# A change to a kernel

A Trainium2 kernel in Tile for eight cores. Each change is traced through the code before it is run; then its result is given, and at the end why.

## The inputs

From the reference program:

~~~python
kernel_name = 'mk_sandwich_d1_jaxref_r8_712bd5'
~~~

The reference program's inputs, by name, type and shape, before any split over the cores:

~~~text
L0_attn_feature: bfloat16 [4, 1024, 128]
L0_attn_wq_w: bfloat16 [128, 128]
L0_attn_wq_b: bfloat16 [128]
L0_attn_w2_w: bfloat16 [128]
L0_attn_w2_b: bfloat16 [1]
L0_attn_ln_g: bfloat16 [128]
L0_attn_ln_b: bfloat16 [128]
L0_ffn_Wq: bfloat16 [128, 128]
L0_ffn_bq: bfloat16 [128]
L0_ffn_Wk: bfloat16 [128, 128]
L0_ffn_bk: bfloat16 [128]
L0_ffn_Wv: bfloat16 [128, 128]
L0_ffn_bv: bfloat16 [128]
L0_ffn_Wo: bfloat16 [128, 128]
L0_ffn_bo: bfloat16 [128]
L0_ffn_Wg: bfloat16 [128, 8]
L0_ffn_bg: bfloat16 [8]
L0_ffn_W1: bfloat16 [8, 128, 512]
L0_ffn_b1: bfloat16 [8, 512]
L0_ffn_W2: bfloat16 [8, 512, 128]
L0_ffn_b2: bfloat16 [8, 128]
L0_ffn_g1: bfloat16 [128]
L0_ffn_be1: bfloat16 [128]
L0_ffn_g2: bfloat16 [128]
L0_ffn_be2: bfloat16 [128]
~~~

## The kernel

This version passes the check below.

~~~python
import ml_dtypes
import numpy as np
from concourse import bass, mybir
F32 = mybir.dt.float32
BF = mybir.dt.bfloat16
AF = mybir.ActivationFunctionType
ALU = mybir.AluOpType
AX = mybir.AxisListType
EPS = 1e-5
LA = 24
NQ = 64 + LA
def input_shard_spec():
    return {"L0_attn_feature": (("core_a", "core_b"), None, None)}
def _bf(a):
    return np.ascontiguousarray(a).astype(ml_dtypes.bfloat16)
def _consts(nc):
    c = {}
    p = np.arange(128)[:, None]
    cc = np.arange(NQ)[None]
    parts = {}
    parts["ident"] = np.eye(128, dtype=np.float32)
    parts["maskc"] = np.where((p < cc + 64) & (p >= cc), 0.0, -1e30).astype(np.float32)
    flag = np.zeros((128, 64 + NQ), np.float32)
    flag[0, 64:] = 1.0
    parts["flag"] = flag
    onehot = np.zeros((128, 129), np.float32)
    onehot[0, 128] = 1.0
    parts["onehot"] = onehot
    hm = np.zeros((128, 16), np.float32)
    for h in range(16):
        hm[h * 8:h * 8 + 8, h] = 1.0
    parts["hm"] = hm
    perm = np.zeros((128, 128), np.float32)
    for m in range(128):
        perm[m ^ 4, m] = 1.0
    parts["perm"] = perm
    c["at"], o = {}, 0
    for k, v in parts.items():
        c["at"][k] = (o, o + v.shape[1])
        o += v.shape[1]
    c["n"] = o
    c["blob"] = nc.inline_tensor(_bf(np.concatenate(list(parts.values()), 1)), name="cblob")
    inv = 1.0 / 10000.0 ** (np.arange(0, 8, 2, dtype=np.float32) / 8)
    t = np.arange(1024, dtype=np.float32)
    fr = t[:, None] * inv[None]
    emb = np.concatenate([fr, fr], -1)
    sgn = np.array([-1, -1, -1, -1, 1, 1, 1, 1], np.float32)
    cosT = np.tile(np.cos(emb).T, (16, 1))
    sinT = np.tile((np.sin(emb) * sgn).T, (16, 1))
    dm = np.zeros((128, 16, 128), np.float32)
    for h in range(16):
        for j in range(8):
            dm[h * 8 + j, h, h * 8 + j] = 1.0
    c["dm"] = nc.inline_tensor(_bf(dm), name="cdm")
    c["rope"] = nc.inline_tensor(np.stack([cosT, sinT], 1).astype(np.float32), name="crope")
    return c
class Op:
    __slots__ = ("eng", "cost", "emit", "deps", "slot", "phase", "first")
    def __init__(self, eng, cost, emit, deps=(), first=0):
        self.eng, self.cost, self.emit, self.deps, self.first = eng, cost, emit, list(deps), first
        self.slot = self.phase = None
OFF = {
    ("pe1", "dve"): 0, ("pe2", "dve"): 1, ("pe1", "act"): 1, ("pe2", "act"): 1,
    ("dve", "pe1"): 1, ("dve", "pe2"): 1, ("act", "pe1"): 1, ("act", "pe2"): 1,
    ("act", "dve"): 0, ("dve", "act"): 1, ("pool", "dve"): 1, ("pool", "pe1"): 1, ("pool", "pe2"): 1,
    ("pool", "act"): 1, ("dve", "pool"): 0, ("act", "pool"): 0, ("pe1", "pe2"): 0, ("pe2", "pe1"): 1,
}
class Planner:
    def __init__(self, nchain, caps, tailcaps):
        self.n, self.caps, self.tail = nchain, caps, tailcaps
        self.used = {}
        self.lists = {}
        self.res = {}
        self.maxslot = nchain - 1
    def cap(self, slot, ph):
        return (self.caps if slot < self.n else self.tail)[ph]
    def find(self, op, lo, over, phases):
        best = None
        for ph in phases:
            s = max(lo, op.first + (1 if ph == "pe1" and op.first > 0 else 0))
            for d in op.deps:
                s = max(s, d.slot + OFF.get((d.phase, ph), 0))
            while True:
                u = self.used.get((s, ph), 0) + over.get((s, ph), 0)
                if u == 0 or u + op.cost <= self.cap(s, ph):
                    break
                s += 1
            if best is None or s < best[0]:
                best = (s, ph)
        return best
    def group(self, ops, resource=None, limit=2, phases=("pe1", "pe2")):
        lo = 0
        while True:
            over = {}
            for k, o in enumerate(ops):
                ph = phases if o.eng == "pe" else (o.eng,)
                o.slot, o.phase = self.find(o, lo if k == 0 else 0, over, ph)
                over[(o.slot, o.phase)] = over.get((o.slot, o.phase), 0) + o.cost
            if resource is None:
                break
            rng = range(ops[0].slot + (1 if ops[0].phase == "pe2" else 0), ops[-1].slot + 1)
            if all(self.res.get((resource, t), 0) < limit for t in rng):
                for t in rng:
                    self.res[(resource, t)] = self.res.get((resource, t), 0) + 1
                break
            lo = ops[0].slot + 1
        for o in ops:
            key = (o.slot, o.phase)
            self.used[key] = self.used.get(key, 0) + o.cost
            self.lists.setdefault(key, []).append(o)
            self.maxslot = max(self.maxslot, o.slot)
        return ops
    def emit(self, slot, ph):
        for op in self.lists.get((slot, ph), ()):
            op.emit()
def kernel(tc, ins, outs):
    nc = tc.nc
    out = outs[0]
    C = _consts(nc)
    pid = nc.partition_id()
    half = pid % 2
    A = lambda k: ins["L0_attn_" + k]
    Fi = lambda k: ins["L0_ffn_" + k]
    V, G, S_, T_ = nc.vector, nc.gpsimd, nc.scalar, nc.tensor
    cp = tc.tile_pool(name="const", bufs=1)
    const = cp.__enter__()
    def ct(shape, dt, name):
        return const.tile(shape, dt, name=name)
    xt = ct([128, 8, 128], BF, "xt")
    xsrc = A("feature")[0, :, :].rearrange("(t p) d -> p t d", p=128)
    nc.sync.dma_start(out=xt[:, 0:2, :], in_=xsrc[:, 0:2, :])
    wq = ct([128, 128], BF, "wq")
    nc.scalar.dma_start(out=wq[:], in_=A("wq_w")[:, :])
    colq = ct([128, 2], BF, "colq")
    nc.sync.dma_start(out=colq[:, 0:1], in_=A("wq_b")[:].rearrange("(d o) -> d o", o=1))
    nc.scalar.dma_start(out=colq[:, 1:2], in_=A("w2_w")[:].rearrange("(d o) -> d o", o=1))
    blob = ct([128, C["n"]], BF, "blob")
    nc.gpsimd.dma_start(out=blob[:], in_=C["blob"][:, :])
    nc.sync.dma_start(out=xt[:, 2:8, :], in_=xsrc[:, 2:8, :])
    nc.scalar.preload_act_table_set("natural_log_exp_and_others")
    cb = {k: blob[:, a:b] for k, (a, b) in C["at"].items()}
    ident, maskc, flag, onehot, hm, perm = (cb[k] for k in ("ident", "maskc", "flag", "onehot", "hm", "perm"))
    W = {}
    for nm in ("Wq", "Wk", "Wv", "Wo"):
        W[nm] = ct([128, 128], BF, nm)
        nc.sync.dma_start(out=W[nm][:], in_=Fi(nm)[:, :])
    rows = ct([64, 128], BF, "rows")
    G.memset(rows[:], 0.0)
    for i, v in enumerate([Fi("bq"), Fi("bk"), Fi("bv")]):
        nc.sync.dma_start(out=rows[i:i + 1, :], in_=v[:].rearrange("(o d) -> o d", o=1))
    nc.sync.dma_start(out=rows[32:64, :], in_=Fi("b1")[:, :].rearrange("e (f p) -> (e f) p", p=128))
    rope = ct([128, 2, 1024], F32, "rope")
    nc.sync.dma_start(out=rope[:], in_=C["rope"][:, :, :])
    bc = {}
    for nm, v in [("lng", A("ln_g")), ("lnb", A("ln_b")), ("bo", Fi("bo")), ("g1", Fi("g1")), ("be1", Fi("be1")),
                  ("g2", Fi("g2")), ("be2", Fi("be2"))]:
        t = ct([128, 128], BF, "bc_" + nm)
        nc.sync.dma_start(out=t[:], in_=v[:].partition_broadcast(128))
        bc[nm] = t
    bgb = ct([128, 8], BF, "bgb")
    nc.sync.dma_start(out=bgb[:], in_=Fi("bg")[:].partition_broadcast(128))
    wg = ct([128, 8], BF, "wg")
    nc.sync.dma_start(out=wg[:], in_=Fi("Wg")[:, :])
    b2 = ct([8, 128], BF, "b2")
    nc.sync.dma_start(out=b2[:], in_=Fi("b2")[:, :])
    w1 = ct([128, 8, 512], BF, "w1")
    w2 = ct([128, 8, 4, 128], BF, "w2")
    for e in range(8):
        nc.sync.dma_start(out=w1[:, e, :], in_=Fi("W1")[e, :, :])
        nc.sync.dma_start(out=w2[:, e, :, :], in_=Fi("W2")[e, :, :].rearrange("(f p) d -> p f d", p=128))
    seq = [(64, 0)] * 4
    a = 64
    while a < 1024:
        s = 16 if a < 256 else 24
        seq.append((a, s))
        a += s
    NS = len(seq)
    UT = ct([128, 1024 + 128], BF, "UT")
    QT = ct([128, 1024 + 128], BF, "QT")
    KT = [ct([128, 129], BF, "KT%d" % i) for i in range(2)]
    Eb = [ct([128, 64 + NQ], BF, "Eb%d" % i) for i in range(2)]
    rd = ct([128, NS + 1], F32, "rd")
    G.memset(UT[:, 64:256], 0.0)
    for k in KT:
        G.memset(k[:, 128:129], 1.0)
    G.memset(KT[0][64:128, 0:128], 0.0)
    G.memset(rd[:, 0:1], 1.0)
    for e in Eb:
        G.tensor_copy(e[:, 0:64], ident[:, 0:64])
    G.memset(UT[:, 256:], 0.0)
    G.memset(QT[:, 1024:], 0.0)
    epst = ct([128, 1], F32, "epst")
    V.memset(epst[:], EPS)
    onet = ct([128, 1], F32, "onet")
    V.memset(onet[:], 1.0)
    dm = ct([128, 16, 128], BF, "dm")
    nc.gpsimd.dma_start(out=dm[:], in_=C["dm"][:, :, :])
    nhalf = ct([128, 8], F32, "nhalf")
    G.memset(nhalf[:], -0.5)
    ftok = ct([128, 8, 128], BF, "ftok")
    uT = ct([128, 1024], BF, "uT")
    x2 = ct([128, 8, 128], F32, "x2")
    ut = ct([128, 8, 128], BF, "ut")
    kT = ct([128, 1024], BF, "kT")
    Vaug = ct([128, 8, 16, 9], BF, "Vaug")
    G.memset(Vaug[:], 1.0)
    Qm = ct([128, 4, 16, 128], BF, "Qm")
    Oacc = ct([128, 4, 16, 9], F32, "Oacc")
    uTo = ct([128, 4, 128], BF, "uTo")
    x2o = ct([128, 4, 128], F32, "x2o")
    uo = ct([128, 4, 128], BF, "uo")
    ropeo = ct([128, 2, 512], F32, "ropeo")
    x1 = ct([128, 4, 128], F32, "x1")
    x1T = ct([128, 512], BF, "x1T")
    x1Tf = ct([128, 512], F32, "x1Tf")
    qf = ct([128, 2], F32, "qf")
    cols = ct([128, 64], F32, "cols")
    colb = ct([128, 64], BF, "colb")
    bsw = ct([128, 2], F32, "bsw")
    hmf = ct([128, 16], F32, "hmf")
    identf = ct([128, 128], F32, "identf")
    bos = ct([128, 128], F32, "bos")
    ubo = ct([128, 4, 128], F32, "ubo")
    wk_cm = tc.tile_pool(name="work", bufs=1)
    work = wk_cm.__enter__()
    psA = tc.tile_pool(name="psA", bufs=1, space=bass.MemoryType.PSUM)
    pa = psA.__enter__()
    ms_cm = tc.manual_schedule()
    ms_cm.__enter__()
    def misc(shape, dt):
        return pa.tile(shape, dt, name="misc", tag="misc", bufs=2)
    def rstd_act(dst, var):
        S_.activation(dst, var, AF.Ln, bias=epst[:])
        S_.activation(dst, dst, AF.Exp, scale=-0.5)
    def rstd_pool(dst, var, n):
        G.tensor_scalar(dst, var, EPS, None, ALU.add)
        G.tensor_tensor(dst, dst, nhalf[:, 0:n], ALU.pow)
    stx = work.tile([128, 8, 6], F32, name="stx")
    mvx = work.tile([128, 8, 2], F32, name="mvx")
    rsx = work.tile([128, 8], F32, name="rsx")
    fTt = [work.tile([128, 128], BF, name="fTt%d" % i) for i in range(8)]
    V.tensor_copy(qf[:], colq[:])
    def f_norm(t):
        V.tensor_scalar(ftok[:, t, :], xt[:, t, :], mvx[:, t, 0:1], rsx[:, t:t + 1], ALU.subtract, ALU.mult)
    def f_stats(t):
        V.bn_stats(stx[:, t, :], xt[:, t, :])
        V.bn_aggr(mvx[:, t, :], stx[:, t, :])
    f_stats(0)
    f_stats(1)
    rstd_act(rsx[:, 0:2], mvx[:, 0:2, 1])
    f_norm(0)
    f_norm(1)
    V.tensor_copy(KT[0][0:64, 0:128], ftok[0:64, 0, :])
    tps = []
    for t in range(2):
        tp = misc([128, 128], BF)
        T_.transpose(tp[:], ftok[:, t, :], ident)
        tps.append(tp)
    for t in range(2):
        S_.copy(fTt[t][:], tps[t][:])
    V.tensor_copy(UT[:, 0:64], tps[0][:, 0:64])
    for t in range(2):
        qp = misc([128, 128], F32)
        T_.matmul(qp[:], lhsT=wq[:], rhs=fTt[t][:], start=True, stop=True)
        V.tensor_scalar(QT[:, t * 128:(t + 1) * 128], qp[:], qf[:, 0:1], qf[:, 1:2], ALU.add, ALU.mult)
    P = Planner(NS, dict(pe1=430, pe2=430, act=960, dve=600, pool=1100),
                dict(pe1=600, pe2=600, act=960, dve=1000, pool=1000))
    op = lambda *a_, **k_: P.group([Op(*a_, **k_)])[0]
    def pe_misc(cost, mk, deps, readers, first=0):
        box = {}
        def em():
            box["t"] = mk()
        ops = [Op("pe", cost, em, deps, first=first)]
        for eng, c, fn in readers:
            ops.append(Op(eng, c, (lambda fn=fn: fn(box["t"])), [ops[0], ops[-1]]))
        return P.group(ops, "misc")[1:]
    def setup():
        def mk():
            t = misc([128, 64], BF)
            T_.transpose(t[:], rows[:], ident[0:64, 0:64])
            return t
        def rdr(t):
            V.tensor_copy(cols[:], t[:])
            V.tensor_copy(colb[:], cols[:])
        c_ = pe_misc(60, mk, [], [("dve", 250, rdr)])[-1]
        def mk2():
            t = misc([128, 2], F32)
            T_.matmul(t[:], lhsT=perm, rhs=colb[:, 0:2], start=True, stop=True)
            return t
        b_ = pe_misc(60, mk2, [c_], [("dve", 70, lambda t: V.tensor_copy(bsw[:], t[:]))])[-1]
        h_ = op("pool", 300, lambda: G.tensor_copy(hmf[:], hm))
        def swp():
            for nm in ("Wq", "Wk"):
                src = W[nm][:].rearrange("p (h s j) -> p h s j", h=16, s=2)
                G.tensor_copy(Wsw[nm][:, :, 0, :], src[:, :, 1, :])
                G.tensor_copy(Wsw[nm][:, :, 1, :], src[:, :, 0, :])
        s_ = op("pool", 700, swp)
        def ro():
            for j in range(2):
                G.tensor_copy(ropeo[:, j, :].rearrange("p (i c) -> p i c", i=4).unsqueeze(2),
                              rope[:, j, :].rearrange("p (i h c) -> p i h c", i=4, h=2)[:, :, H, :])
        r_ = op("pool", 1100, ro)
        op("pool", 250, lambda: G.tensor_copy(identf[:], ident))
        bvb = ct([128, 128], BF, "bvb")
        v_ = op("pool", 500, lambda: G.tensor_scalar(bvb[:], ident, 0.0, cols[:, 2:3], ALU.mult, ALU.add), [c_])
        def mk3():
            t = misc([128, 128], F32)
            T_.matmul(t[:], lhsT=bvb[:], rhs=W["Wo"][:], start=True, stop=True)
            return t
        pe_misc(107, mk3, [v_], [("dve", 202, lambda t: V.tensor_tensor(bos[:], t[:], bc["bo"][:], ALU.add))])
        return c_, b_, h_, s_, r_
    H = bass.ds(half, 1)
    Wsw = {nm: ct([128, 16, 2, 4], BF, nm + "sw") for nm in ("Wq", "Wk")}
    def front(t):
        s_ = op("dve", 277, lambda: f_stats(t))
        p_ = op("act", 310, lambda: rstd_act(rsx[:, t:t + 1], mvx[:, t, 1:2]), [s_])
        n_ = op("dve", 223, lambda: f_norm(t), [p_])
        def mk():
            tp = misc([128, 128], BF)
            T_.transpose(tp[:], ftok[:, t, :], ident)
            return tp
        c_ = pe_misc(107, mk, [n_], [("act", 158, lambda tp: S_.copy(fTt[t][:], tp[:]))])[-1]
        def mk2():
            qp = misc([128, 128], F32)
            T_.matmul(qp[:], lhsT=wq[:], rhs=fTt[t][:], start=True, stop=True)
            return qp
        pe_misc(107, mk2, [c_], [("dve", 320, lambda qp: V.tensor_scalar(
            QT[:, t * 128:(t + 1) * 128], qp[:], qf[:, 0:1], qf[:, 1:2], ALU.add, ALU.mult))])
    kdone, vdone, qmdone = {}, {}, {}
    x2done, utdone = {}, {}
    def ln_ops(src, dst, tag, dep, fused=None, eng="dve"):
        st = work.tile([128, 6], F32, name="st" + tag)
        mv = work.tile([128, 2], F32, name="mv" + tag)
        rs = work.tile([128, 1], F32, name="rs" + tag)
        def f():
            V.bn_stats(st[:], src)
            V.bn_aggr(mv[:], st[:])
        a_ = op("dve", 277, f, dep)
        b_ = op("act", 310, lambda: rstd_act(rs[:], mv[:, 1:2]), [a_])
        e = {"dve": V, "pool": G}[eng]
        return op(eng, 260 if eng == "dve" else 492,
                  lambda: e.tensor_scalar(dst, src, mv[:, 0:1], rs[:], ALU.subtract, ALU.mult), [b_])
    def post(t, first, setup_ops):
        c_, b_, h_, sw_, ro_ = setup_ops
        th = work.tile([128, 128], F32, name="th%d" % t)
        y = work.tile([128, 128], F32, name="y%d" % t)
        o1 = work.tile([128, 128], F32, name="o1%d" % t)
        def mk():
            tp = misc([128, 128], BF)
            T_.transpose(tp[:], UT[:, t * 128:(t + 1) * 128], ident)
            return tp
        r = pe_misc(107, mk, [], [("act", 158, lambda tp: S_.activation(th[:], tp[:], AF.Exp, scale=-2.0))], first=first)[-1]
        def sig():
            S_.activation(th[:], th[:], AF.Ln, bias=onet[:])
            S_.activation(th[:], th[:], AF.Exp, scale=-1.0)
        r = op("act", 500, sig, [r])
        d = op("dve", 202, lambda: V.scalar_tensor_tensor(y[:], th[:], 2.0, ftok[:, t, :], ALU.mult, ALU.mult), [r])
        d = ln_ops(y[:], y[:], "a%d" % t, [d])
        def aff():
            G.tensor_mul(o1[:], y[:], bc["lng"][:])
            G.tensor_add(o1[:], o1[:], bc["lnb"][:])
        d = op("pool", 800, aff, [d])
        d = ln_ops(o1[:], o1[:], "b%d" % t, [d])
        d = op("pool", 390, lambda: G.tensor_add(x2[:, t, :], o1[:], xt[:, t, :]), [d])
        x2done[t] = d
        d = ln_ops(x2[:, t, :], ut[:, t, :], "c%d" % t, [d])
        utdone[t] = d
        def mk2():
            tp = misc([128, 128], BF)
            T_.transpose(tp[:], ut[:, t, :], ident)
            return tp
        d = pe_misc(107, mk2, [d], [("act", 158, lambda tp: S_.copy(uT[:, t * 128:(t + 1) * 128], tp[:]))])[-1]
        ud = d
        sl = slice(t * 128, (t + 1) * 128)
        t1 = work.tile([128, 128], F32, name="t1%d" % t)
        t2 = work.tile([128, 128], F32, name="t2%d" % t)
        def mk3():
            p = misc([128, 2, 128], F32)
            T_.matmul(p[:, 0, :], lhsT=W["Wk"][:], rhs=uT[:, sl], start=True, stop=True)
            T_.matmul(p[:, 1, :], lhsT=Wsw["Wk"][:].rearrange("p a b c -> p (a b c)"), rhs=uT[:, sl], start=True, stop=True)
            return p
        r = pe_misc(214, mk3, [ud, b_, sw_], [
            ("dve", 263, lambda p: V.scalar_tensor_tensor(t1[:], p[:, 0, :], cols[:, 1:2], rope[:, 0, sl], ALU.add, ALU.mult)),
            ("dve", 263, lambda p: V.scalar_tensor_tensor(t2[:], p[:, 1, :], bsw[:, 1:2], rope[:, 1, sl], ALU.add, ALU.mult))])
        kdone[t] = op("pool", 409, lambda: G.tensor_add(kT[:, sl], t1[:], t2[:]), r)
        def mk4():
            p = misc([128, 128], F32)
            T_.matmul(p[:], lhsT=uT[:, sl], rhs=W["Wv"][:], start=True, stop=True)
            return p
        vdone[t] = pe_misc(107, mk4, [ud], [("act", 158, lambda p: S_.copy(
            Vaug[:, t, :, 0:8], p[:].rearrange("p (h j) -> p h j", h=16)))])[-1]
        if t % 2 == 1:
            i = t // 2
            osl = slice(i * 128, (i + 1) * 128)
            g_ = op("pool", 230, lambda: G.tensor_copy(
                uTo[:, i, :].unsqueeze(1), uT[:].rearrange("p (i h c) -> p i h c", i=4, h=2)[:, i, H, :]), [ud])
            q1 = work.tile([128, 128], F32, name="q1%d" % t)
            q2 = work.tile([128, 128], F32, name="q2%d" % t)
            qb = work.tile([128, 128], BF, name="qb%d" % t)
            def mk5():
                p = misc([128, 2, 128], F32)
                T_.matmul(p[:, 0, :], lhsT=W["Wq"][:], rhs=uTo[:, i, :], start=True, stop=True)
                T_.matmul(p[:, 1, :], lhsT=Wsw["Wq"][:].rearrange("p a b c -> p (a b c)"), rhs=uTo[:, i, :], start=True, stop=True)
                return p
            r = pe_misc(214, mk5, [g_, ro_], [
                ("dve", 263, lambda p: V.scalar_tensor_tensor(q1[:], p[:, 0, :], cols[:, 0:1], ropeo[:, 0, osl], ALU.add, ALU.mult)),
                ("dve", 263, lambda p: V.scalar_tensor_tensor(q2[:], p[:, 1, :], bsw[:, 0:1], ropeo[:, 1, osl], ALU.add, ALU.mult))])
            d = op("pool", 409, lambda: G.tensor_add(qb[:], q1[:], q2[:]), r)
            ds_ = []
            for r4 in range(4):
                def mk6(r4=r4):
                    p = misc([128, 4, 128], F32)
                    for c in range(4):
                        T_.matmul(p[:, c, :], lhsT=dm[:, 4 * r4 + c, :], rhs=qb[:], start=True, stop=True)
                    return p
                if i == 3 and r4 % 2:
                    ds_.append(pe_misc(230, mk6, [d], [("dve", 598, lambda p, r4=r4: V.tensor_copy(Qm[:, i, 4 * r4:4 * r4 + 4, :], p[:]))])[-1])
                else:
                    ds_.append(pe_misc(230, mk6, [d], [("act", 478, lambda p, r4=r4: S_.copy(Qm[:, i, 4 * r4:4 * r4 + 4, :], p[:]))])[-1])
            qmdone[i] = ds_
            def own():
                G.tensor_copy(x2o[:, i, :].unsqueeze(1), x2[:].rearrange("p (i h) c -> p i h c", i=4)[:, i, H, :])
                G.tensor_copy(uo[:, i, :].unsqueeze(1), ut[:].rearrange("p (i h) c -> p i h c", i=4)[:, i, H, :])
                G.tensor_add(ubo[:, i, :], uo[:, i, :], bos[:])
            op("pool", 850, own, [utdone[t], x2done[t]])
    st_ = dict(units=[], evac=None)
    SC = float(1.0 / np.sqrt(8.0))
    def job(i, kts, firstjob):
        box = {}
        order = [(kt, r) for kt in kts for r in range(4)]
        n = len(order)
        lastav = None
        for x, (kt, r) in enumerate(order):
            ub_ = {}
            def s_em(kt=kt, r=r, ub_=ub_):
                ub_["s"] = pa.tile([128, 512], F32, name="su", tag="su", bufs=2)
                T_.matmul(ub_["s"][:], lhsT=kT[:, kt * 128:(kt + 1) * 128],
                          rhs=Qm[:, i, 4 * r:4 * r + 4, :].rearrange("p h c -> p (h c)"), start=True, stop=True)
            so = Op("pe", 215, s_em, [kdone[kt], vdone[kt], qmdone[i][r]])
            def e_em(ub_=ub_):
                ub_["e"] = work.tile([128, 512], BF, name="eu", tag="eu", bufs=6)
                S_.activation(ub_["e"][:], ub_["s"][:], AF.Exp, scale=SC)
            eo = Op("act", 478, e_em, [so])
            P.group([so, eo], "su", phases=("pe2",))
            def av_em(kt=kt, r=r, ub_=ub_, x=x):
                if x == 0:
                    box["acc"] = pa.tile([128, 16, 9], F32, name="acc", tag="acc", bufs=1)
                for c in range(4):
                    h = 4 * r + c
                    T_.matmul(box["acc"][:, h, :], lhsT=ub_["e"][:, c * 128:(c + 1) * 128], rhs=Vaug[:, kt, h, :],
                              start=(x == 0 and c == 0), stop=(x >= n - 4), skip_group_check=True)
            deps = [eo]
            if x == 0 and st_["evac"] is not None:
                deps.append(st_["evac"])
            if lastav is not None:
                deps.append(lastav)
            lastav = op("pe", 110, av_em, deps)
        def ev():
            if firstjob:
                V.tensor_copy(Oacc[:, i, :, :], box["acc"][:])
            else:
                V.tensor_tensor(Oacc[:, i, :, :], box["acc"][:], Oacc[:, i, :, :], ALU.add)
        st_["evac"] = op("dve", 220, ev, [lastav])
        return st_["evac"]
    x1done = {}
    def after(i, dep):
        rdn = work.tile([128, 16], F32, name="rdn%d" % i)
        on = work.tile([128, 16, 8], BF, name="on%d" % i)
        onT = work.tile([128, 128], BF, name="onT%d" % i)
        def nrm():
            V.reciprocal(rdn[:], Oacc[:, i, :, 8])
            V.tensor_tensor(on[:], Oacc[:, i, :, 0:8], rdn[:].unsqueeze(2).to_broadcast([128, 16, 8]), ALU.mult)
        d = op("dve", 450, nrm, [dep])
        def mk():
            tp = misc([128, 128], BF)
            T_.transpose(tp[:], on[:].rearrange("p h j -> p (h j)"), ident)
            return tp
        d = pe_misc(107, mk, [d], [("dve", 131, lambda tp: V.tensor_copy(onT[:], tp[:]))])[-1]
        def mk2():
            p = misc([128, 128], F32)
            T_.matmul(p[:], lhsT=onT[:], rhs=W["Wo"][:], start=True, stop=True)
            return p
        d = pe_misc(107, mk2, [d], [("dve", 202, lambda p: V.tensor_tensor(x1[:, i, :], p[:], ubo[:, i, :], ALU.add))])[-1]
        d = ln_ops(x1[:, i, :], x1[:, i, :], "d%d" % i, [d])
        def aff():
            G.tensor_mul(x1[:, i, :], x1[:, i, :], bc["g1"][:])
            G.tensor_add(x1[:, i, :], x1[:, i, :], bc["be1"][:])
        d = op("pool", 800, aff, [d])
        def mk3():
            p = misc([128, 128], F32)
            T_.transpose(p[:], x1[:, i, :], identf[:])
            return p
        sl = slice(i * 128, (i + 1) * 128)
        def rdr(p):
            V.tensor_copy(x1T[:, sl], p[:])
            V.tensor_copy(x1Tf[:, sl], p[:])
        x1done[i] = pe_misc(400, mk3, [d], [("dve", 400, rdr)])[-1]
    for t in (2, 3):
        front(t)
    so_ = setup()
    for t in range(4, 8):
        front(t)
    firsts = []
    for t in range(8):
        c_ = [k for k, (a_, s_) in enumerate(seq) if a_ >= 128 * (t + 1)]
        firsts.append(c_[0] if c_ else NS)
    seen = [False] * 4
    def jobs(i, kts):
        e = job(i, kts, not seen[i])
        seen[i] = True
        return e
    for t in range(8):
        post(t, firsts[t], so_)
    jobs(0, [0, 1])
    jobs(0, [2, 3])
    jobs(1, [0, 1, 2, 3])
    jobs(0, [4, 5])
    jobs(1, [4, 5])
    jobs(2, [0, 1, 2, 3, 4, 5])
    after(0, jobs(0, [6, 7]))
    after(1, jobs(1, [6, 7]))
    after(2, jobs(2, [6, 7]))
    after(3, jobs(3, list(range(8))))
    def chain_s(k):
        a_, s_ = seq[k]
        T_.matmul(spb[k][:], lhsT=UT[:, a_ - 64:a_ + 64], rhs=QT[:, a_:a_ + NQ], start=False, stop=True)
    def pre_s(k):
        spb[k] = pa.tile([128, NQ], F32, name="sp", tag="sp", bufs=1)
        T_.matmul(spb[k][:], lhsT=ident, rhs=maskc, start=True, stop=False)
    def pre_v(k):
        s_ = seq[k][1]
        vpb[k] = pa.tile([128, 129], F32, name="vp", tag="vp", bufs=1)
        T_.matmul(vpb[k][:], lhsT=flag[:, s_:s_ + 128], rhs=onehot, start=True, stop=False)
    spb, vpb = {}, {}
    pre_s(0)
    chain_s(0)
    pre_v(0)
    for k, (a, s) in enumerate(seq):
        E, K, Kn = Eb[k % 2], KT[k % 2], KT[(k + 1) % 2]
        S_.activation(E[:, 64:], spb[k][:], AF.Exp, scale=rd[:, k:k + 1])
        vt = pa.tile([128, LA + NQ], F32, name="vt", tag="vt", bufs=1)
        T_.matmul(vt[:], lhsT=K[:, 0:128], rhs=E[:, 64 - LA:], start=True, stop=True)
        T_.matmul(vpb[k][:], lhsT=E[:, s:s + 128], rhs=K[:], start=False, stop=True)
        V.tensor_copy(UT[:, a - LA:a + NQ], vt[:])
        V.reciprocal(rd[:, k + 1:k + 2], vpb[k][:, 128:129])
        V.tensor_scalar(Kn[:, 0:128], vpb[k][:, 0:128], rd[:, k + 1:k + 2], None, ALU.mult)
        if k + 1 < NS:
            pre_s(k + 1)
        P.emit(k, "pe1")
        if k + 1 < NS:
            chain_s(k + 1)
        P.emit(k, "act")
        P.emit(k, "pe2")
        if k + 1 < NS:
            pre_v(k + 1)
        P.emit(k, "dve")
        P.emit(k, "pool")
    off = 1024 - seq[-1][1] - seq[-1][0]
    vt = pa.tile([128, LA + NQ], F32, name="vt", tag="vt", bufs=1)
    p0 = 64 + 1024 - (seq[-1][0] + seq[-1][1])
    T_.matmul(vt[:, 0:LA], lhsT=KT[NS % 2][:, 0:128], rhs=ident[:, p0 - LA:p0], start=True, stop=True)
    V.tensor_copy(UT[:, 1024 - LA:1024], vt[:, 0:LA])
    for k in range(NS, P.maxslot + 1):
        for ph in ("pe1", "act", "pe2", "dve", "pool"):
            P.emit(k, ph)
    ms_cm.__exit__(None, None, None)
    psA.__exit__(None, None, None)
    psC = tc.tile_pool(name="psC", bufs=1, space=bass.MemoryType.PSUM)
    pc = psC.__enter__()
    wgf = ct([128, 8], F32, "wgf")
    V.tensor_copy(wgf[:], wg[:])
    bgf = ct([128, 8], F32, "bgf")
    V.tensor_copy(bgf[:], bgb[:])
    lg = ct([128, 4, 8], F32, "lg")
    lp = pc.tile([128, 4, 8], F32, name="lp", tag="y", bufs=2)
    for i in range(4):
        T_.matmul(lp[:, i, :], lhsT=x1Tf[:, i * 128:(i + 1) * 128], rhs=wgf[:], start=True, stop=True)
        V.tensor_tensor(lg[:, i, :], lp[:, i, :], bgf[:], ALU.add)
    m8 = ct([128, 4, 8], F32, "m8")
    nm1 = ct([128, 4], F32, "nm1")
    ex = ct([128, 4, 8], F32, "ex")
    comb = ct([128, 4, 8], F32, "comb")
    sm = ct([128, 4], F32, "sm")
    for i in range(4):
        V.max(m8[:, i, :], lg[:, i, :])
    V.tensor_scalar(nm1[:], m8[:, :, 0], -1.0, None, ALU.mult)
    for i in range(4):
        S_.activation(ex[:, i, :], lg[:, i, :], AF.Exp, bias=nm1[:, i:i + 1])
        V.scalar_tensor_tensor(comb[:, i, :], lg[:, i, :], m8[:, i, 1:2], ex[:, i, :], ALU.is_ge, ALU.mult)
    V.tensor_reduce(sm[:], comb[:], AX.X, ALU.add)
    V.reciprocal(sm[:], sm[:])
    for i in range(4):
        V.tensor_scalar(comb[:, i, :], comb[:, i, :], sm[:, i:i + 1], None, ALU.mult)
    combb = ct([128, 4, 8], BF, "combb")
    V.tensor_copy(combb[:], comb[:])
    cT = pc.tile([8, 512], BF, name="cT", tag="y", bufs=2)
    for i in range(4):
        T_.transpose(cT[:, i * 128:(i + 1) * 128], combb[:, i, :], ident)
    cTs = ct([8, 512], BF, "cTs")
    V.tensor_copy(cTs[:], cT[:])
    ac = ct([128, 4, 128], F32, "ac")
    yb = pc.tile([128, 4, 128], F32, name="yb", tag="y", bufs=2)
    for i in range(4):
        T_.matmul(yb[:, i, :], lhsT=cTs[:, i * 128:(i + 1) * 128], rhs=b2[:], start=True, stop=True)
    V.tensor_tensor(ac[:], yb[:], x1[:], ALU.add)
    for e in range(8):
        hs = work.tile([128, 4, 512], BF, name="hs", bufs=2)
        for f in range(4):
            hp = pc.tile([128, 512], F32, name="hp", tag="h", bufs=4)
            T_.matmul(hp[:], lhsT=w1[:, e, f * 128:(f + 1) * 128], rhs=x1T[:], start=True, stop=True)
            S_.activation(hs[:, f, :], hp[:], AF.Gelu, bias=cols[:, 32 + e * 4 + f:33 + e * 4 + f])
        yp = pc.tile([128, 4, 128], F32, name="yp", tag="y", bufs=2)
        for i in range(4):
            for f in range(4):
                T_.matmul(yp[:, i, :], lhsT=hs[:, f, i * 128:(i + 1) * 128], rhs=w2[:, e, f, :], start=(f == 0), stop=(f == 3))
        for i in range(4):
            V.scalar_tensor_tensor(ac[:, i, :], yp[:, i, :], comb[:, i, e:e + 1], ac[:, i, :], ALU.mult, ALU.add)
    def stats4(src, tag):
        st = work.tile([128, 4, 6], F32, name="st" + tag)
        mv = work.tile([128, 4, 2], F32, name="mv" + tag)
        rs = work.tile([128, 4], F32, name="rs" + tag)
        for i in range(4):
            V.bn_stats(st[:, i, :], src[:, i, :])
            V.bn_aggr(mv[:, i, :], st[:, i, :])
        rstd_pool(rs[:], mv[:, :, 1], 4)
        return mv, rs
    mv, rs = stats4(ac, "e")
    for i in range(4):
        V.tensor_scalar(ac[:, i, :], ac[:, i, :], mv[:, i, 0:1], rs[:, i:i + 1], ALU.subtract, ALU.mult)
        G.tensor_mul(ac[:, i, :], ac[:, i, :], bc["g2"][:])
        G.tensor_add(ac[:, i, :], ac[:, i, :], bc["be2"][:])
    mv, rs = stats4(ac, "f")
    mine = ct([128, 512], BF, "mine")
    for i in range(4):
        V.tensor_scalar(ac[:, i, :], ac[:, i, :], mv[:, i, 0:1], rs[:, i:i + 1], ALU.subtract, ALU.mult)
        G.tensor_add(mine[:, i * 128:(i + 1) * 128], ac[:, i, :], x2o[:, i, :])
    every = ct([128, 8, 512], BF, "every")
    with tc.collective(replica_groups=[list(range(8))], shared_outs=[every[:]], sems=1) as cc:
        (recv,) = cc.sems
        cc.remote_dma_broadcast_einops(every[:], mine[:], remote_sem=recv, repeat="R p f -> S p R f")
        cc.wait_inc(recv, 16, acquire=[every[:]])
    for r in range(8):
        dst = out[r // 2, :, :].rearrange("(i h p) d -> h p i d", h=2, p=128)[r % 2]
        (nc.sync if r % 2 else nc.scalar).dma_start(out=dst, in_=every[:, r, :].rearrange("p (i d) -> p i d", i=4))
    psC.__exit__(None, None, None)
    wk_cm.__exit__(None, None, None)
    cp.__exit__(None, None, None)
~~~

## The check

Each version is built for the chip and then run in the instruction-level simulator with its race detector on. The run must end, and the outputs must be finite and agree with the reference within bounds. A version can fail by a data race, a semaphore race, a deadlock, NaN or inf, wrong values, a read of memory that it has not written, or a refusal by the build. The simulator fills memory that was never written with NaN and refuses most reads of bytes that still belong to an earlier tile. Tile gives a tile its slot at its first write; tiles of one tag take their slots in the order in which the code first writes them, while other ready work may be reordered; a deadlock over slots is found when the kernel is built.

## Change 1, to the kernel above

~~~diff
--- before.py
+++ after.py
@@ -9,6 +9,8 @@
 EPS = 1e-5
 LA = 24
 NQ = 64 + LA
+TOL = 0.03
+DLO, DHI = 1e-25, 1e30
 def input_shard_spec():
     return {"L0_attn_feature": (("core_a", "core_b"), None, None)}
 def _bf(a):
@@ -113,6 +115,12 @@
     def emit(self, slot, ph):
         for op in self.lists.get((slot, ph), ()):
             op.emit()
+class Direct:
+    def group(self, ops, *a, **k):
+        for o in ops:
+            o.slot, o.phase = 0, o.eng
+            o.emit()
+        return ops
 def kernel(tc, ins, outs):
     nc = tc.nc
     out = outs[0]
@@ -191,6 +199,8 @@
     G.memset(QT[:, 1024:], 0.0)
     epst = ct([128, 1], F32, "epst")
     V.memset(epst[:], EPS)
+    onesb = ct([128, 1], BF, "onesb")
+    V.memset(onesb[:], 1.0)
     onet = ct([128, 1], F32, "onet")
     V.memset(onet[:], 1.0)
     dm = ct([128, 16, 128], BF, "dm")
@@ -238,7 +248,7 @@
     stx = work.tile([128, 8, 6], F32, name="stx")
     mvx = work.tile([128, 8, 2], F32, name="mvx")
     rsx = work.tile([128, 8], F32, name="rsx")
-    fTt = [work.tile([128, 128], BF, name="fTt%d" % i) for i in range(8)]
+    fTt = [ct([128, 128], BF, "fTt%d" % i) for i in range(8)]
     V.tensor_copy(qf[:], colq[:])
     def f_norm(t):
         V.tensor_scalar(ftok[:, t, :], xt[:, t, :], mvx[:, t, 0:1], rsx[:, t:t + 1], ALU.subtract, ALU.mult)
@@ -423,6 +433,42 @@
                 G.tensor_copy(uo[:, i, :].unsqueeze(1), ut[:].rearrange("p (i h) c -> p i h c", i=4)[:, i, H, :])
                 G.tensor_add(ubo[:, i, :], uo[:, i, :], bos[:])
             op("pool", 850, own, [utdone[t], x2done[t]])
+    NB = 15
+    KC = [ct([128, 129], BF, "KC%d" % i) for i in range(3)]
+    EC = [ct([128, 128], BF, "EC%d" % i) for i in range(3)]
+    for i in range(3):
+        op("pool", 400, lambda i=i: (G.memset(KC[i][:, 128:129], 1.0), G.tensor_copy(EC[i][:, 0:64], ident[:, 0:64])))
+    cnt = ct([128, NB + 4], F32, "cnt")
+    def verify(j, first):
+        a = 64 * (j + 1)
+        kc, ec = KC[j % 3], EC[j % 3]
+        def mk():
+            tp = misc([128, 128], BF)
+            T_.transpose(tp[:], UT[:, a - 64:a + 64], ident)
+            return tp
+        d1 = pe_misc(107, mk, [], [("dve", 150, lambda tp: V.tensor_copy(kc[:, 0:128], tp[:]))], first=first)[-1]
+        def mk2():
+            p = misc([128, 64], F32)
+            T_.matmul(p[:], lhsT=ident, rhs=maskc[:, 0:64], start=True, stop=False)
+            T_.matmul(p[:], lhsT=UT[:, a - 64:a + 64], rhs=QT[:, a:a + 64], start=False, stop=True)
+            return p
+        d2 = pe_misc(107, mk2, [], [("act", 110, lambda p: S_.activation(ec[:, 64:128], p[:], AF.Exp))], first=first)[-1]
+        rz = work.tile([128, 1], F32, name="rz%d" % j)
+        res = work.tile([128, 128], BF, name="res", bufs=3)
+        ok = work.tile([128, 128], BF, name="ok", bufs=3)
+        def mk3():
+            p = misc([128, 129], F32)
+            T_.matmul(p[:], lhsT=flag[:, 0:128], rhs=onehot, start=True, stop=False)
+            T_.matmul(p[:], lhsT=ec[:], rhs=kc[:], start=False, stop=True)
+            return p
+        def rdr(p):
+            V.reciprocal(rz[:], p[:, 128:129])
+            V.scalar_tensor_tensor(res[:], p[:, 0:128], rz[:], kc[:, 0:128], ALU.mult, ALU.subtract)
+        d3 = pe_misc(120, mk3, [d1, d2], [("dve", 350, rdr)])[-1]
+        def count():
+            V.tensor_scalar(ok[:], res[:], TOL, None, ALU.is_le)
+            V.scalar_tensor_tensor(ok[:], res[:], -TOL, ok[:], ALU.is_ge, ALU.mult, accum_out=cnt[:, j:j + 1])
+        op("dve", 330, count, [d3])
     st_ = dict(units=[], evac=None)
     SC = float(1.0 / np.sqrt(8.0))
     def job(i, kts, firstjob):
@@ -463,6 +509,10 @@
         st_["evac"] = op("dve", 220, ev, [lastav])
         return st_["evac"]
     x1done = {}
+    def den_ok(i):
+        t = work.tile([128, 16], F32, name="dok%d" % i)
+        V.tensor_scalar(t[:], Oacc[:, i, :, 8], DLO, None, ALU.is_ge)
+        V.scalar_tensor_tensor(t[:], Oacc[:, i, :, 8], DHI, t[:], ALU.is_le, ALU.mult, accum_out=cnt[:, NB + i:NB + i + 1])
     def after(i, dep):
         rdn = work.tile([128, 16], F32, name="rdn%d" % i)
         on = work.tile([128, 16, 8], BF, name="on%d" % i)
@@ -470,6 +520,7 @@
         def nrm():
             V.reciprocal(rdn[:], Oacc[:, i, :, 8])
             V.tensor_tensor(on[:], Oacc[:, i, :, 0:8], rdn[:].unsqueeze(2).to_broadcast([128, 16, 8]), ALU.mult)
+        op("dve", 250, lambda: den_ok(i), [dep])
         d = op("dve", 450, nrm, [dep])
         def mk():
             tp = misc([128, 128], BF)
@@ -511,6 +562,9 @@
         return e
     for t in range(8):
         post(t, firsts[t], so_)
+        for j in (2 * t - 1, 2 * t):
+            if j >= 0:
+                verify(j, firsts[t])
     jobs(0, [0, 1])
     jobs(0, [2, 3])
     jobs(1, [0, 1, 2, 3])
@@ -565,75 +619,149 @@
             P.emit(k, ph)
     ms_cm.__exit__(None, None, None)
     psA.__exit__(None, None, None)
-    psC = tc.tile_pool(name="psC", bufs=1, space=bass.MemoryType.PSUM)
-    pc = psC.__enter__()
+    mine = ct([128, 512], BF, "mine")
     wgf = ct([128, 8], F32, "wgf")
     V.tensor_copy(wgf[:], wg[:])
     bgf = ct([128, 8], F32, "bgf")
     V.tensor_copy(bgf[:], bgb[:])
-    lg = ct([128, 4, 8], F32, "lg")
-    lp = pc.tile([128, 4, 8], F32, name="lp", tag="y", bufs=2)
-    for i in range(4):
-        T_.matmul(lp[:, i, :], lhsT=x1Tf[:, i * 128:(i + 1) * 128], rhs=wgf[:], start=True, stop=True)
-        V.tensor_tensor(lg[:, i, :], lp[:, i, :], bgf[:], ALU.add)
-    m8 = ct([128, 4, 8], F32, "m8")
-    nm1 = ct([128, 4], F32, "nm1")
-    ex = ct([128, 4, 8], F32, "ex")
-    comb = ct([128, 4, 8], F32, "comb")
-    sm = ct([128, 4], F32, "sm")
-    for i in range(4):
-        V.max(m8[:, i, :], lg[:, i, :])
-    V.tensor_scalar(nm1[:], m8[:, :, 0], -1.0, None, ALU.mult)
-    for i in range(4):
-        S_.activation(ex[:, i, :], lg[:, i, :], AF.Exp, bias=nm1[:, i:i + 1])
-        V.scalar_tensor_tensor(comb[:, i, :], lg[:, i, :], m8[:, i, 1:2], ex[:, i, :], ALU.is_ge, ALU.mult)
-    V.tensor_reduce(sm[:], comb[:], AX.X, ALU.add)
-    V.reciprocal(sm[:], sm[:])
-    for i in range(4):
-        V.tensor_scalar(comb[:, i, :], comb[:, i, :], sm[:, i:i + 1], None, ALU.mult)
-    combb = ct([128, 4, 8], BF, "combb")
-    V.tensor_copy(combb[:], comb[:])
-    cT = pc.tile([8, 512], BF, name="cT", tag="y", bufs=2)
-    for i in range(4):
-        T_.transpose(cT[:, i * 128:(i + 1) * 128], combb[:, i, :], ident)
-    cTs = ct([8, 512], BF, "cTs")
-    V.tensor_copy(cTs[:], cT[:])
-    ac = ct([128, 4, 128], F32, "ac")
-    yb = pc.tile([128, 4, 128], F32, name="yb", tag="y", bufs=2)
-    for i in range(4):
-        T_.matmul(yb[:, i, :], lhsT=cTs[:, i * 128:(i + 1) * 128], rhs=b2[:], start=True, stop=True)
-    V.tensor_tensor(ac[:], yb[:], x1[:], ALU.add)
-    for e in range(8):
-        hs = work.tile([128, 4, 512], BF, name="hs", bufs=2)
-        for f in range(4):
-            hp = pc.tile([128, 512], F32, name="hp", tag="h", bufs=4)
-            T_.matmul(hp[:], lhsT=w1[:, e, f * 128:(f + 1) * 128], rhs=x1T[:], start=True, stop=True)
-            S_.activation(hs[:, f, :], hp[:], AF.Gelu, bias=cols[:, 32 + e * 4 + f:33 + e * 4 + f])
-        yp = pc.tile([128, 4, 128], F32, name="yp", tag="y", bufs=2)
-        for i in range(4):
+    def moe(pc, work):
+        lg = work.tile([128, 4, 8], F32, name="lg")
+        lp = pc.tile([128, 4, 8], F32, name="lp", tag="y", bufs=2)
+        for i in range(4):
+            T_.matmul(lp[:, i, :], lhsT=x1Tf[:, i * 128:(i + 1) * 128], rhs=wgf[:], start=True, stop=True)
+            V.tensor_tensor(lg[:, i, :], lp[:, i, :], bgf[:], ALU.add)
+        m8 = work.tile([128, 4, 8], F32, name="m8")
+        nm1 = work.tile([128, 4], F32, name="nm1")
+        ex = work.tile([128, 4, 8], F32, name="ex")
+        comb = work.tile([128, 4, 8], F32, name="comb")
+        sm = work.tile([128, 4], F32, name="sm")
+        for i in range(4):
+            V.max(m8[:, i, :], lg[:, i, :])
+        V.tensor_scalar(nm1[:], m8[:, :, 0], -1.0, None, ALU.mult)
+        for i in range(4):
+            S_.activation(ex[:, i, :], lg[:, i, :], AF.Exp, bias=nm1[:, i:i + 1])
+            V.scalar_tensor_tensor(comb[:, i, :], lg[:, i, :], m8[:, i, 1:2], ex[:, i, :], ALU.is_ge, ALU.mult)
+        V.tensor_reduce(sm[:], comb[:], AX.X, ALU.add)
+        V.reciprocal(sm[:], sm[:])
+        for i in range(4):
+            V.tensor_scalar(comb[:, i, :], comb[:, i, :], sm[:, i:i + 1], None, ALU.mult)
+        combb = work.tile([128, 4, 8], BF, name="combb")
+        V.tensor_copy(combb[:], comb[:])
+        cT = pc.tile([8, 512], BF, name="cT", tag="y", bufs=2)
+        for i in range(4):
+            T_.transpose(cT[:, i * 128:(i + 1) * 128], combb[:, i, :], ident)
+        cTs = work.tile([8, 512], BF, name="cTs")
+        V.tensor_copy(cTs[:], cT[:])
+        ac = work.tile([128, 4, 128], F32, name="ac")
+        yb = pc.tile([128, 4, 128], F32, name="yb", tag="y", bufs=2)
+        for i in range(4):
+            T_.matmul(yb[:, i, :], lhsT=cTs[:, i * 128:(i + 1) * 128], rhs=b2[:], start=True, stop=True)
+        V.tensor_tensor(ac[:], yb[:], x1[:], ALU.add)
+        for e in range(8):
+            hs = work.tile([128, 4, 512], BF, name="hs", bufs=2)
             for f in range(4):
-                T_.matmul(yp[:, i, :], lhsT=hs[:, f, i * 128:(i + 1) * 128], rhs=w2[:, e, f, :], start=(f == 0), stop=(f == 3))
-        for i in range(4):
-            V.scalar_tensor_tensor(ac[:, i, :], yp[:, i, :], comb[:, i, e:e + 1], ac[:, i, :], ALU.mult, ALU.add)
-    def stats4(src, tag):
-        st = work.tile([128, 4, 6], F32, name="st" + tag)
-        mv = work.tile([128, 4, 2], F32, name="mv" + tag)
-        rs = work.tile([128, 4], F32, name="rs" + tag)
-        for i in range(4):
-            V.bn_stats(st[:, i, :], src[:, i, :])
-            V.bn_aggr(mv[:, i, :], st[:, i, :])
-        rstd_pool(rs[:], mv[:, :, 1], 4)
-        return mv, rs
-    mv, rs = stats4(ac, "e")
-    for i in range(4):
-        V.tensor_scalar(ac[:, i, :], ac[:, i, :], mv[:, i, 0:1], rs[:, i:i + 1], ALU.subtract, ALU.mult)
-        G.tensor_mul(ac[:, i, :], ac[:, i, :], bc["g2"][:])
-        G.tensor_add(ac[:, i, :], ac[:, i, :], bc["be2"][:])
-    mv, rs = stats4(ac, "f")
-    mine = ct([128, 512], BF, "mine")
-    for i in range(4):
-        V.tensor_scalar(ac[:, i, :], ac[:, i, :], mv[:, i, 0:1], rs[:, i:i + 1], ALU.subtract, ALU.mult)
-        G.tensor_add(mine[:, i * 128:(i + 1) * 128], ac[:, i, :], x2o[:, i, :])
+                hp = pc.tile([128, 512], F32, name="hp", tag="h", bufs=4)
+                T_.matmul(hp[:], lhsT=w1[:, e, f * 128:(f + 1) * 128], rhs=x1T[:], start=True, stop=True)
+                S_.activation(hs[:, f, :], hp[:], AF.Gelu, bias=cols[:, 32 + e * 4 + f:33 + e * 4 + f])
+            yp = pc.tile([128, 4, 128], F32, name="yp", tag="y", bufs=2)
+            for i in range(4):
+                for f in range(4):
+                    T_.matmul(yp[:, i, :], lhsT=hs[:, f, i * 128:(i + 1) * 128], rhs=w2[:, e, f, :], start=(f == 0), stop=(f == 3))
+            for i in range(4):
+                V.scalar_tensor_tensor(ac[:, i, :], yp[:, i, :], comb[:, i, e:e + 1], ac[:, i, :], ALU.mult, ALU.add)
+        def stats4(src, tag):
+            st = work.tile([128, 4, 6], F32, name="st" + tag)
+            mv = work.tile([128, 4, 2], F32, name="mv" + tag)
+            rs = work.tile([128, 4], F32, name="rs" + tag)
+            for i in range(4):
+                V.bn_stats(st[:, i, :], src[:, i, :])
+                V.bn_aggr(mv[:, i, :], st[:, i, :])
+            rstd_pool(rs[:], mv[:, :, 1], 4)
+            return mv, rs
+        mv, rs = stats4(ac, "e")
+        for i in range(4):
+            V.tensor_scalar(ac[:, i, :], ac[:, i, :], mv[:, i, 0:1], rs[:, i:i + 1], ALU.subtract, ALU.mult)
+            G.tensor_mul(ac[:, i, :], ac[:, i, :], bc["g2"][:])
+            G.tensor_add(ac[:, i, :], ac[:, i, :], bc["be2"][:])
+        mv, rs = stats4(ac, "f")
+        for i in range(4):
+            V.tensor_scalar(ac[:, i, :], ac[:, i, :], mv[:, i, 0:1], rs[:, i:i + 1], ALU.subtract, ALU.mult)
+            G.tensor_add(mine[:, i * 128:(i + 1) * 128], ac[:, i, :], x2o[:, i, :])
+    psC = tc.tile_pool(name="psC", bufs=1, space=bass.MemoryType.PSUM)
+    pc = psC.__enter__()
+    good = ct([128, 1], F32, "good")
+    bad = ct([128, 1], BF, "bad")
+    badi = ct([1, 1], mybir.dt.int32, "badi")
+    V.tensor_reduce(good[:], cnt[:], AX.X, ALU.add)
+    V.tensor_scalar(bad[:], good[:], NB * 128 + 64 - 0.5, None, ALU.is_lt)
+    bp = pc.tile([1, 1], F32, name="bp", tag="y", bufs=2)
+    T_.matmul(bp[:], lhsT=bad[:], rhs=onesb[:], start=True, stop=True)
+    V.tensor_copy(badi[:], bp[:])
+    moe(pc, work)
+    psC.__exit__(None, None, None)
+    wk_cm.__exit__(None, None, None)
+    badv = nc.values_load(badi[0:1, 0:1], min_val=0, max_val=128)
+    with tc.If(badv > 0):
+        psF = tc.tile_pool(name="psF", bufs=1, space=bass.MemoryType.PSUM)
+        pa = psF.__enter__()
+        wkf = tc.tile_pool(name="workf", bufs=1)
+        work = wkf.__enter__()
+        P = Direct()
+        q1c = work.tile([128, 1], BF, name="q1c")
+        win = work.tile([128, 64], BF, name="win")
+        prod = work.tile([128, 64], F32, name="prod")
+        vcol = work.tile([128, 1], F32, name="vcol")
+        er = work.tile([1, 65], F32, name="er")
+        mr = work.tile([1, 2], F32, name="mr")
+        onesr = work.tile([1, 128], F32, name="onesr")
+        V.memset(onesr[:], 1.0)
+        V.tensor_copy(UT[:, 0:64], fTt[0][:, 0:64])
+        with tc.For_i(64, 1024, 1) as row:
+            V.tensor_copy(q1c[:], QT[:, bass.ds(row, 1)])
+            V.tensor_copy(win[:], UT[:, bass.ds(row - 64, 64)])
+            p = pa.tile([1, 64], F32, name="fs", tag="fs", bufs=1)
+            T_.matmul(p[:], lhsT=q1c[:], rhs=win[:], start=True, stop=True)
+            V.memset(er[:, 64:65], 0.0)
+            V.tensor_copy(er[:, 0:64], p[:])
+            V.tensor_reduce(mr[:, 0:1], er[:], AX.X, ALU.max, negate=True)
+            S_.activation(er[:], er[:], AF.Exp, bias=mr[:, 0:1])
+            V.tensor_reduce(mr[:, 1:2], er[:], AX.X, ALU.add)
+            V.reciprocal(mr[:, 1:2], mr[:, 1:2])
+            V.tensor_scalar(er[:], er[:], mr[:, 1:2], None, ALU.mult)
+            pb = pa.tile([128, 64], F32, name="fb", tag="fb", bufs=1)
+            T_.matmul(pb[:], lhsT=onesr[:], rhs=er[:, 0:64], start=True, stop=True)
+            V.tensor_tensor(prod[:], pb[:], win[:], ALU.mult)
+            V.tensor_reduce(vcol[:], prod[:], AX.X, ALU.add)
+            V.tensor_copy(UT[:, bass.ds(row, 1)], vcol[:])
+        done = Op("dve", 0, lambda: None)
+        P.group([done])
+        for t in range(8):
+            post(t, 0, [done] * 5)
+        for i in range(4):
+            for h in range(16):
+                sp_ = pa.tile([128, 1024], F32, name="fS", tag="fS", bufs=1)
+                for c in range(2):
+                    T_.matmul(sp_[:, c * 512:(c + 1) * 512], lhsT=Qm[:, i, h, :], rhs=kT[:, c * 512:(c + 1) * 512], start=True, stop=True)
+                nm = work.tile([128, 1], F32, name="nm")
+                ef = work.tile([128, 1024], BF, name="ef")
+                eT = work.tile([128, 8, 128], BF, name="eT")
+                V.tensor_reduce(nm[:], sp_[:], AX.X, ALU.max, negate=True)
+                V.tensor_scalar(nm[:], nm[:], SC, None, ALU.mult)
+                S_.activation(ef[:], sp_[:], AF.Exp, scale=SC, bias=nm[:])
+                eP = pa.tile([128, 8, 128], BF, name="eP", tag="eP", bufs=1)
+                for kt in range(8):
+                    T_.transpose(eP[:, kt, :], ef[:, kt * 128:(kt + 1) * 128], ident)
+                V.tensor_copy(eT[:], eP[:])
+                oP = pa.tile([128, 9], F32, name="oP", tag="oP", bufs=1)
+                for kt in range(8):
+                    T_.matmul(oP[:], lhsT=eT[:, kt, :], rhs=Vaug[:, kt, h, :], start=(kt == 0), stop=(kt == 7))
+                V.tensor_copy(Oacc[:, i, h, :], oP[:])
+            after(i, done)
+        psF.__exit__(None, None, None)
+        psG = tc.tile_pool(name="psG", bufs=1, space=bass.MemoryType.PSUM)
+        moe(psG.__enter__(), work)
+        psG.__exit__(None, None, None)
+        wkf.__exit__(None, None, None)
     every = ct([128, 8, 512], BF, "every")
     with tc.collective(replica_groups=[list(range(8))], shared_outs=[every[:]], sems=1) as cc:
         (recv,) = cc.sems
@@ -642,6 +770,4 @@
     for r in range(8):
         dst = out[r // 2, :, :].rearrange("(i h p) d -> h p i d", h=2, p=128)[r % 2]
         (nc.sync if r % 2 else nc.scalar).dma_start(out=dst, in_=every[:, r, :].rearrange("p (i d) -> p i d", i=4))
-    psC.__exit__(None, None, None)
-    wk_cm.__exit__(None, None, None)
     cp.__exit__(None, None, None)
~~~

### Trace

1. The hunks in order.
   - `TOL`, `DLO` and `DHI` are added, with a `Direct` planner that emits at once.
   - `onesb` is added, and `fTt` moves from `work` to the const pool.
   - `verify(j, first)` is added with `KC`, `EC`, `cnt` and the tags `res` and `ok` (bufs=3), plus three `misc` PSUM tiles per call.
   - `den_ok` is added and called from `after`; `verify` is called after each `post`.
   - The tail becomes `moe(pc, work)`. The count is reduced to `badi`, read by `values_load`, and `tc.If(badv > 0)` holds a fallback with pools `psF`, `workf` and `psG`.
   - The pool exits move ahead of the `If`.

2. `Direct.group` sets `o.slot, o.phase = 0, o.eng`, emits in list order and returns `ops`. `pe_misc` takes `[1:]` and `op` takes `[0]`, and both shapes match. Names `P`, `pa` and `work` are rebound in `kernel`, and `op`, `misc`, `post`, `ln_ops` and `after` look them up when called. `moe` takes its own `work`, so `stats4` uses that parameter. Every fallback tile therefore comes from an open pool.

3. Does `verify` read `UT` before it is final? For `t`, `j` is `2*t-1` and `2*t`, so the highest column is `64*(j+2)` = 128(t+1) at `j=2t`.
   - At t=0 only j=0 runs: `UT[:, 0:128]`, with first slot 8 (a=128).
   - At t=3, j=5 and 6 end at columns 448 and 512.
   - At t=7, j=13 and 14 end at 960 and 1024, with `first=NS`, after the closing `V.tensor_copy(UT[:, 1024 - LA:1024], ...)`.

   The bound is the one `post(t)` uses. With `first > 0`, phase pe1 is moved one slot on, and in pe1 or pe2 the read is emitted after the copy of `UT`. Closed by `firsts`.

4. Is every byte of `kc` and `ec` written? `KC[i][:, 128:129]` and `EC[i][:, 0:64]` are pool ops of cost 400, planned before `setup()`. Cap 1100 puts two in slot 0 and one in slot 1, all before slot 8. `kc[:, 0:128]` and `ec[:, 64:128]` come from d1 and d2, which d3 names as deps; dve to PE and act to PE are both offset 1.
   The displaced setup work moves only slightly: `h_` stays in slot 0, `swp` fits slot 1 (400+700) and `ro` slot 2. Their main consumers carry `sw_` and `ro_`, and `bvb` carries `c_`. No read moves ahead of its write.

5. Is the mathematics of the count right? `flag[:, 0:128]` has ones in row 0 from column 64, so the denominator gains 1 on output rows 64 to 127 only. Rows 0 to 63 use identity columns, with sum 1. The mask keeps `p >= cc` and `p < cc + 64`, so query a+c sees positions a-64+c to a+c-1. The residual is the fixed-point map applied once to `kc`, minus `kc`.
   `accum_out` fills columns 0 to 14, and `den_ok` fills 15 to 18, so all of `NB + 4` = 19 columns are written before `tensor_reduce`. A full score is 15*128+4*16 = 1984; the threshold is 1983.5.

6. `kc` and `ec` rotate with period 3. Could j=14 overwrite j=11 before its reader is emitted? j=11 starts near a=896 and j=14 at NS, about six slots later. A late d3 would yield a false count, since program order still gives Tile a dependency on both accesses. That leads to the fallback rather than to unordered access. It does not by itself change a result, provided the fallback is right.

7. Can `res` deadlock at three slots? `count(j)` follows `rdr(j)` on dve and costs 330; the next `rdr` costs 350 and is planned later. A slot with room for 350 between `rdr(j)` and `count(j)` would already have taken `count(j)`. Four live `res` tiles would need such gaps repeatedly. `ok` is first written and last read in one op. No cycle is found there.

8. PSUM in the first part is misc 2, su 2, acc, sp, vp and vt 1 each: 8 banks. The `[128,129]` F32 tile is 516 bytes, one bank. `verify` holds `misc` through `P.group(ops, "misc")`, the same count of two. `psC` takes y 2 and h 4; `bp` uses tag y and is read by `V.tensor_copy(badi[:], bp[:])` before later reuse.
   In the fallback, fs 1, fb 1, misc 2, fS 2 (4096 bytes), eP 1 (2048 bytes) and oP 1 give exactly 8. `psF` exits before `psG`. The two matmuls into `sp_` each fill one 512-column bank. It fits.

9. Operand legality of the new instructions.
   - `scalar_tensor_tensor(res, p, rz, kc)` has one PSUM tensor input; the Trainium skill on PSUM allows at most one for VectorE. The same holds for `pb` with `win`.
   - The fp32 matmul `onesr` [1,128] by `er` [1,64] gives [128,64]. `bad` by `onesb` gives [1,1], at most 128, an exact value in F32 and within `max_val=128`.
   - The bf16 transposes into `eP` have even, unit-step runs, so each pair fills one aligned word.
   - The accumulators are F32 and Pool is handed no PSUM.

   No refusal appears.

10. Does the fallback read anything lost with `work` or `psA`? It reads `fTt[0]`, `QT`, `xt`, `ftok`, `cols`, `bsw`, `rope`, `ropeo`, `Wsw`, `dm`, `bos`, `identf` and `x1`: all const. `fTt` was moved for exactly this. `Vaug[..., 8]` keeps its ones because `post` writes 0:8 only.
    Loop: row 64 reads columns 0 to 63; row 544 reads 480 to 543; row 1023 reads 959 to 1022 and writes 1023. All are in bounds. `er` column 64 is 0 and enters the maximum, and its exponential supplies the added 1. Each row uses finished predecessors. `kT`, `Qm` and `Oacc` are rebuilt before `after`, and `nm` carries `-SC*max`. The values agree with the main path.

11. Is `mine` safe when the branch is skipped? `moe(pc, work)` writes all four 128-column parts before the `If`; the second `moe` rewrites them inside it. The broadcast follows both. `every` is first created afterwards. Tile's ordering covers `badi` as a read tile. How `values_load` spreads the register is not printed.

12. Space: `work` (with `eu`) is released before `workf`. The fallback's tiles are near 45 KiB by the same per-`t` buffers plus `ef`, `eT`, `hs` and `ac`. Const grows by about 4 KiB, and `Qm` at 16 KiB, `w1`, `w2`, `rope` and `every` at 8 KiB each leave the total well below the limit.

13. Weighing: no certain fault is found. The riskiest new access is `badi` through `values_load` into a dynamic `If` with a nested `For_i`, whose construction rests on the builder. The most delicate memory access is `verify`'s read of `UT`, closed by `firsts[t]`; a false count costs only the fallback, which gives the same values. The forecast is a pass, with the remaining risk a build refusal or a cycle over slots.

Verdict before the run: it passes the check (chance of passing: 73 in 100).

### Result

The version passed the check.

## Why change 1 passed

A near version deadlocked:

~~~text
concourse.bass_interp.DeadlockException: Deadlock detected!
Core 0, ins I-3287, BassTilePoolBoundary (release boundary of pool work) from kernel.py::702 deadlocked waiting for instruction I-3317, InstTensorCopy from kernel.py::718 to complete in instruction I-3287
Core 0, ins I-3302, BassTileConditionalBlock from kernel.py::704 deadlocked waiting for instruction I-3287, BassTilePoolBoundary (release boundary of pool work) from kernel.py::702 to complete in instruction I-3302
Core 0, ins I-6240, InstRemoteDMABroadcastHostgenTriggerAnt from kernel.py::768 deadlocked waiting for instruction I-6227, InstTensorTensor from kernel.py::689 to complete in instruction I-6240
[cut]
~~~

From that version to this one:

~~~diff
--- before.py
+++ after.py
@@ -249,5 +249,5 @@
     mvx = work.tile([128, 8, 2], F32, name="mvx")
     rsx = work.tile([128, 8], F32, name="rsx")
-    fTt = [work.tile([128, 128], BF, name="fTt%d" % i) for i in range(8)]
+    fTt = [ct([128, 128], BF, "fTt%d" % i) for i in range(8)]
     V.tensor_copy(qf[:], colq[:])
     def f_norm(t):
~~~

The easiest place to break was the fallback's first use of an old tile: `V.tensor_copy(UT[:, 0:64], fTt[0][:, 0:64])` stands inside `tc.If(badv > 0)`, while `wk_cm.__exit__(None, None, None)` closes `work` ahead of that `If`. Every other old tile that the block reads comes from the const pool, and its scratch comes from `workf`.

The line that keeps it right is `fTt = [ct([128, 128], BF, "fTt%d" % i) for i in range(8)]`: the const pool stays open until the closing `cp.__exit__`.

The near version kept `fTt` in `work`. Its message shows the cycle. I-3287, the release boundary of pool `work`, waits for tensor copy I-3317. Conditional block I-3302 waits for I-3287. I-3317 is on line 718, which by the line numbers of the diff is the copy above, the block's reader of `fTt[0]`, and it cannot run before its block. I-6240, the broadcast, waits for I-6227 on line 689, the add into `mine`; its number, above the block's, puts it in the second `moe`, so it is a follower.

The deciding rule: a pool's release waits for the reader of its tile, and a later conditional block that opens a pool on the released bytes, as this one does with `workf`, waits for that release. A reader inside the block closes the cycle. The message comes from `concourse.bass_interp`, and in it the conditional block waits as a whole, so the cycle does not turn on which way the branch would go.

On a chip. No chip run of this version is shown, and a pass in the simulator leaves that open.

The trace in hindsight. The forecast was right. Step 10 decided it: it asked what the fallback reads that was lost with `work`, and named `fTt` "moved for exactly this". It did not state the cycle that the old placement makes, and step 13 ranked other accesses as riskier.

Step 6: "about six slots later" is one too many. `firsts[6]` is slot 43, with a=904, and `NS` is 48: five slots.

Step 12: "Const grows by about 4 KiB" is false. The new tiles add 3,678 unpadded bytes, while `ac`, `cTs`, `lg` and the others moved out remove 3,680.

The pass settles the build of `values_load`, the `If` and the nested `For_i`, left open in steps 11 and 13. It does not show that the fallback ran, so step 10's "values agree" is not run.

To carry over. When a pool's exit is moved ahead of a conditional block that opens a pool on its bytes, check every older tile read inside the block: one that belongs to the closed pool makes the release wait for the block and the block for the release.
